# A change to a kernel

A Trainium2 kernel in raw Bass. Each change is traced through the code before it is run; then its result is given, and at the end why.

## The inputs

From the reference program:

~~~python
kernel_name = 'mk_gnn_resnorm_d1_gnn_r32_26100f'
_drawn_inputs = setup_inputs
def setup_inputs(seed: int=0):
    np.random.seed(seed)
    _w = jnp.asarray
    def _rec_inputs():
        import jax
        import jax.numpy as jnp
        _gk = jax.random.key(seed)
        x = -0.000202 + 1 * jax.random.normal(jax.random.fold_in(_gk, 1), (3125, 64), jnp.float32)
        _s = jax.random.randint(jax.random.fold_in(_gk, 2), (50000,), 0, 3125, jnp.int32)
        _d = jax.random.randint(jax.random.fold_in(_gk, 3), (50000,), 0, 3125, jnp.int32)
        _loop = jnp.arange(3125, dtype=jnp.int32)
        src = jnp.concatenate([_s, _d, _loop])
        dst = jnp.concatenate([_d, _s, _loop])
        _o = jnp.argsort(dst, stable=True)
        src = src[_o]
        dst = dst[_o]
        edge_attr_32 = -5.16925e-05 + 1.00005 * jax.random.normal(jax.random.fold_in(_gk, 12), (103125, 32), jnp.float32)
        return (x, src, dst, edge_attr_32)
    x, src, dst, edge_attr_32 = _rec_inputs()
    def _L0_gnn_setup():
        import jax, jax.numpy as jnp
        import numpy as np
        N_NODES = 3125
        N_EDGES = 100000
        EDGE_OUT = 32
        HID = 128
        NODE_OUT = 64
        N_GRAPHS = 16
        key = jax.random.key(seed)
        ks = jax.random.split(key, 9)
        x = jax.random.normal(ks[0], (N_NODES, 64), dtype=jnp.float32)
        edge_index = jax.random.randint(ks[1], (2, N_EDGES), 0, N_NODES, dtype=jnp.int64)
        edge_attr = jax.random.normal(ks[2], (N_EDGES, EDGE_OUT), dtype=jnp.float32)
        u = jax.random.normal(ks[3], (N_GRAPHS, 1), dtype=jnp.float32)
        batch = jnp.sort(jax.random.randint(ks[4], (N_NODES,), 0, N_GRAPHS, dtype=jnp.int64))
        d_in = 3 * EDGE_OUT + 1
        W1 = jax.random.normal(ks[5], (d_in, HID), dtype=jnp.float32) / np.sqrt(d_in)
        b1 = jnp.zeros((HID,), dtype=jnp.float32)
        W2 = jax.random.normal(ks[6], (HID, NODE_OUT), dtype=jnp.float32) / np.sqrt(HID)
        b2 = jnp.zeros((NODE_OUT,), dtype=jnp.float32)
        return {'x': x, 'edge_index': edge_index, 'edge_attr': edge_attr, 'u': u, 'batch': batch, 'W1': W1, 'b1': b1, 'W2': W2, 'b2': b2}
    _L0_gnn_all = _L0_gnn_setup()
    _L0_gnn_in = {k: v for k, v in _L0_gnn_all.items() if k in ('u', 'W1', 'b1', 'W2', 'b2')}
    del _L0_gnn_all
    return {'x': x, 'src': src, 'dst': dst, 'edge_attr_32': edge_attr_32, 'L0_gnn_u': _L0_gnn_in['u'], 'L0_gnn_W1': _L0_gnn_in['W1'], 'L0_gnn_b1': _L0_gnn_in['b1'], 'L0_gnn_W2': _L0_gnn_in['W2'], 'L0_gnn_b2': _L0_gnn_in['b2']}
def setup_inputs(seed=0):
    import zlib
    import numpy as np
    out = dict(_drawn_inputs(seed))
    spreads = {'L0_gnn_b1': (0.0, 0.278), 'L0_gnn_b2': (0.0, 0.1)}
    factors = {'L0_gnn_u': 2.897}
    for name, (base, spread) in spreads.items():
        noise = np.random.default_rng([zlib.crc32(name.encode()), seed]).standard_normal(out[name].shape)
        drawn = base * np.exp(spread * noise) if base else spread * noise
        out[name] = jnp.asarray(drawn.astype(out[name].dtype))
    for name, factor in factors.items():
        out[name] = (out[name] * factor).astype(out[name].dtype)
    return out
~~~

## The kernel

This version passes the check below. Parts that the changes do not touch are left out, as marked.

~~~python
import concourse.bass as bass
from concourse import mybir
from contextlib import ExitStack
F32 = mybir.dt.float32
BF16 = mybir.dt.bfloat16
F16 = mybir.dt.float16
I32 = mybir.dt.int32
U32 = mybir.dt.uint32
ALU = mybir.AluOpType
ACT = mybir.ActivationFunctionType
AX = mybir.AxisListType
P = 128
N_NODES = 3125
N_EDGES = 103125
FE = 32
FN = 64
FR = 2 * FE
HID = 128
LO = 33
HI = P - LO
BT = 8
GB = 10
HALF = GB // 2
GT = GB * BT
N_GROUPS = N_EDGES // (P * GT)
N_BATCH = N_GROUPS * GB
MAIN = N_GROUPS * GT
REST = N_EDGES - P * MAIN
REST_T = REST // P
TAIL = REST - P * REST_T
# ... lines 31 to 37 stand in the diff
NODE_J = N_NODES // NODE_P
CHUNK = 134
FMAX = 3.4028234663852886e38
ROUND = 12582912.0
EPS = 1e-5
RING_J = 5
FIRST_GROUP = [sum(PARTS[:s]) for s in range(NP_ + 1)]
M = [PARTS[s] * GT + (RT if s == NP_ - 1 else 0) for s in range(NP_)]
CHUNKS = []
for _m in M:
    _n = -(-_m // CHUNK)
    _step = -(-_m // _n)
# ... lines 50 to 64 stand in the diff
    ends_d = [nc.dram_tensor(f"ends_{s}", [HI * LO], F32, kind="Internal").ap() for s in range(NP_)]
    counts_d = [nc.dram_tensor(f"counts_{s}", [HI * LO], F32, kind="Internal").ap() for s in range(NP_)]
    def by_partition(a):
        return a.rearrange("(p n) -> p n", p=NODE_P)
    with ExitStack() as ctx:
        def sb(name, shape, dt=F32):
            return ctx.enter_context(nc.sbuf_tensor(name, shape, dt))
        def bank(name, dt=F32):
            return ctx.enter_context(nc.psum_tensor(name, [P, 512 if dt == F32 else 1024], dt))
        def sem(name):
            return ctx.enter_context(nc.semaphore(name))
# ... lines 76 to 81 left out
        row_f = sb("row_f", [P, 1])
# ... lines 83 to 86 left out
        before = sb("before", [P, P], BF16)
# ... lines 88 to 104 left out
        runs = sb("runs", [P, 2, LO, SLOT])
# ... lines 106 to 111 left out
        place = sb("place", [P, GB, BT], U32)
# ... lines 113 to 115 left out
        has_n = sb("has_n", [NODE_P, NP_, NODE_J])
        cap_n = sb("cap_n", [NODE_P, NP_, NODE_J])
# ... lines 118 to 120 left out
        at_n = sb("at_n", [NODE_P, NP_, NODE_J], U32)
        head_p = sb("head_p", [NODE_P, RING_J, P], BF16)
        head_c = sb("head_c", [NODE_P, RING_J, MMAX], BF16)
        same = sb("same", [P, MMAX])
        cap = sb("cap", [P, MMAX])
# ... lines 126 to 131 stand in the diff
        xs = sb("xs", [P, 2, CHUNK, FE])
        rs = sb("rs", [P, 2, CHUNK, FR])
        last = sb("last", [P, FR])
# ... lines 135 to 139 left out
        carry = sb("carry", [P, FR])
        mended = sb("mended", [P, NP_, FR])
        got = sb("got", [NODE_P, 2, NODE_J, FR])
        feat = sb("feat", [NODE_P, NODE_J, 3 * FE])
        cnt_all = sb("cnt_all", [NODE_P, NODE_J])
        cnt_1 = sb("cnt_1", [NODE_P, NODE_J])
        inv = sb("inv", [NODE_P, NODE_J])
        has_all = sb("has_all", [NODE_P, NODE_J])
# ... lines 148 to 150 left out
        b1_s = sb("b1_s", [HID, 1])
        bias1 = sb("bias1", [HID, 1])
        w2_s = sb("w2_s", [HID, FN])
        b2_s = sb("b2_s", [1, FN])
# ... lines 155 to 160 stand in the diff
        y = rs[0:NODE_P, 0, 0:NODE_J, :]
        sq = rs[0:NODE_P, 0, NODE_J:2 * NODE_J, :]
        o_s = rs[0:NODE_P, 0, 2 * NODE_J:3 * NODE_J, :]
        mean = sb("mean", [NODE_P, NODE_J])
        var = sb("var", [NODE_P, NODE_J])
        std = sb("std", [NODE_P, NODE_J])
        rstd = sb("rstd", [NODE_P, NODE_J])
        hot_tp = [bank(f"hot_tp{k}", BF16) for k in range(2)]
        match = [bank(f"match{k}") for k in range(2)]
        steps_p = bank("steps_p")
        entry_p = bank("entry_p")
        hist_p = bank("hist_p")
        misc_p = bank("misc_p")
# ... lines 174 to 196 left out
        picked_ready = sem("picked_ready")
# ... lines 198 to 209 left out
        rs_out = [sem(f"rs_out{k}") for k in range(2)]
# ... lines 211 to 213 left out
        carry_tr = sem("carry_tr")
        carry_ready = sem("carry_ready")
# ... lines 216 to 222 stand in the diff
        ft_p = sem("ft_p")
        ft_ready = sem("ft_ready")
        h_p = sem("h_p")
        h_ready = sem("h_ready")
# ... lines 227 to 232 stand in the diff
            return [p for p in PLAN if p[0] == kind]
        def batches(s):
            return FIRST_GROUP[s] * GB, FIRST_GROUP[s + 1] * GB, s == NP_ - 1
        class Steps:
            def __init__(self):
                self.n = 0
            def inc(self, ins):
                ins.then_inc(dve_step, 1)
                self.n = self.n + 1
            def wait(self, eng):
                eng.wait_ge(dve_step, self.n)
        block = ctx.enter_context(nc.Block())
        @block.sync
        def _(sp):
            sp.dma_start(key_i[:, 0:MAIN], src[0:P * MAIN].rearrange("(p t) -> p t", p=P)).then_inc(key_loaded, 16)
            sp.dma_start(key_i[:, MAIN:MAIN + REST_T],
                         src[P * MAIN:N_EDGES - TAIL].rearrange("(p t) -> p t", p=P)).then_inc(key_loaded, 16)
            sp.wait_ge(made, 1)
# ... lines 251 to 253 left out
            def load_rows(g):
                for h in range(2):
                    if not (isinstance(g, int) and g == 0):
                        sp.wait_ge(scattered, g * GB - GB + HALF * h + HALF)
# ... lines 258 to 266 left out
            sp.dma_start(b2_s[:, :], b2.rearrange("(a n) -> a n", a=1)).then_inc(w_loaded, 16)
            sp.dma_start(x_s[:, :, :].rearrange("p a b -> p (a b)"),
                         x.rearrange("(p j) f -> p (j f)", p=NODE_P)).then_inc(x_loaded, 16)
            def load_chunk(s, c):
                k = FIRST_CHUNK[s] + c
                if c == 0:
                    sp.wait_ge(scattered, batches(s)[1] + (s == NP_ - 1))
                    if s == NP_ - 1:
                        sp.wait_ge(pad_out, 16)
                if k >= 2:
                    sp.wait_ge(scanned, k - 1)
                a, b = CHUNKS[s][c]
                sp.dma_start(xs[:, k % 2, 0:b - a, :].rearrange("p a b -> p (a b)"),
                             sorted_d[s].rearrange("(p m) f -> p (m f)", p=P)[:, a * FE:b * FE]).then_inc(xs_in[k % 2], 16)
            for s in range(NP_):
# ... lines 282 to 287 left out
                if s == NP_ - 1:
                    sp.wait_ge(scattered, N_BATCH - GB + 1)
                    sp.dma_start(rows[:, 0, 0:REST_T, :].rearrange("p a b -> p (a b)"),
                                 edges[P * MAIN:N_EDGES - TAIL, :].rearrange("(p t) f -> p (t f)", p=P)).then_inc(rest_in, 16)
# ... lines 292 to 300 stand in the diff
            pool.iota(diff[:, :], pattern=[[1, P]], base=0, channel_multiplier=-1).then_inc(made, 1)
            pool.iota(ramp_i[:, :], pattern=[[1, 512]], base=0, channel_multiplier=0).then_inc(made, 1)
            pool.iota(row0[:, :], pattern=[[0, 1]], base=0, channel_multiplier=1).then_inc(made, 1)
            pool.iota(slot_i[:, :], pattern=[[0, LO], [1, SLOT]], base=0, channel_multiplier=0).then_inc(made, 1)
            def scatter_tile(s, slot, t, n, par):
                pool.indirect_dma_start(
                    out=sorted_d[s], out_offset=bass.IndirectOffsetOnAxis(ap=place[0:n, slot, t:t + 1], axis=0),
                    in_=rows[0:n, slot, t, :], in_offset=None).then_inc(scat[par], 16)
            def retire(b, par, only=None):
                pool.wait_ge(scat[par], (b - par) * (8 * BT) + 16 * BT if only is None else only)
                pool.sem_inc(scattered, 1)
            def scatter_group(s, g, at_start=False):
                for k in range(GB):
                    b = g * GB + k
                    pool.wait_ge(place_ready, b + 1)
                    if k % HALF == 0:
                        pool.wait_ge(rows_in[k // HALF], g * 16 + 16)
# ... lines 318 to 322 left out
            def mend_rows(s):
                k0, k1 = FIRST_CHUNK[s], FIRST_CHUNK[s + 1]
                pool.wait_ge(carry_ready, s + 1)
                for par in range(2):
                    n = len([k for k in range(k1) if k % 2 == par])
                    if n:
                        pool.wait_ge(rs_out[par], 16 * n)
# ... lines 330 to 336 stand in the diff
                    in_=mended[:, s, :], in_offset=None).then_inc(mend_out, 16)
            def fetch_nodes(s):
                pool.wait_ge(mend_out, 16 * (s + 1))
                if s >= 2:
                    pool.wait_ge(got_used, s - 1)
# ... lines 342 to 355 stand in the diff
                    pool.wait_ge(rest_in, 32)
                    for t in range(RT):
                        scatter_tile(NP_ - 1, 0, t, P if t < REST_T else TAIL, 0)
                    retire(N_BATCH - 1, 1)
# ... lines 360 to 367 stand in the diff
            def copy_batch(b, par, nt=BT):
                act.wait_ge(step_cnt, b + 1)
                if not (isinstance(b, int) and b < 2):
                    act.wait_ge(parts_ready, b - 1)
                nc.scalar.copy(steps[0:HI, par, :, 1:1 + nt],
                               steps_p[0:HI, 0:LO * BT].rearrange("p (l t) -> p l t", t=BT)[:, :, 0:nt]).then_inc(steps_ready, 1)
# ... lines 374 to 388 left out
            for step in PLAN:
                if step[0] == "count":
                    s = step[1]
# ... lines 392 to 397 stand in the diff
                    act.dma_start(end_n[:, s, :], by_partition(ends_d[s][0:N_NODES])).then_inc(table_in, 16)
                    act.dma_start(cnt_n[:, s, :], by_partition(counts_d[s][0:N_NODES])).then_inc(table_in, 16)
                elif step[0] == "place":
                    if not started:
                        started = True
                        copy_batch(0, 0)
                    def pair(b0, short_next=False):
# ... lines 405 to 412 stand in the diff
                    with act.Fori(first_b, last_b - 2 * short, 2) as b:
                        pair(b)
                    if short:
# ... lines 416 to 418 left out
                elif step[0] == "scan":
# ... lines 420 to 423 left out
                    act.dma_start(scanned_d[s].rearrange("(p m) f -> p (m f)", p=P)[:, a * FR:b * FR],
                                  rs[:, k % 2, 0:b - a, :].rearrange("p a b -> p (a b)")).then_inc(rs_out[k % 2], 16)
                elif step[0] == "carry" and step[1] == 0:
# ... lines 427 to 444 stand in the diff
                pe.wait_ge(c_hot, a + 1)
                for t in range(nt):
                    ins = nc.tensor.matmul(hist_p[0:HI, 0:LO], hot_c[:, par, t, 0:HI], hot_c[:, par, t, HI:P],
# ... lines 448 to 484 left out
            for step in PLAN:
                if step[0] == "count":
                    s = step[1]
                    a0, a1, short = batches(s)
# ... lines 489 to 506 left out
                    if s == NP_ - 1:
                        pe.wait_ge(w_loaded, 96)
                        pe.wait_ge(table_ready, NP_)
                        nc.tensor.matmul(hist_p[:, 200:201], w1_u[:, :], u_s[:, :], start=True, stop=True).then_inc(bias_p, 1)
                        nc.tensor.matmul(hist_p[0:NODE_P, 128:128 + FN], one_row[:, 0:NODE_P], b2_s[:, :],
                                         start=True, stop=True).then_inc(bias_p, 1)
                elif step[0] == "place":
                    if not started:
                        started = True
                        turn_batch(0, 0)
                    def pair(b0, short_next=False):
# ... lines 518 to 525 stand in the diff
                    with pe.Fori(first_b, last_b - 2 * short, 2) as b:
                        pair(b)
                    if short:
# ... lines 529 to 543 left out
                elif step[0] == "carry":
# ... lines 545 to 551 left out
                    pe.wait_ge(carried_ready, s + 1)
                    nc.tensor.transpose(misc_p[:, 3 * P:3 * P + FR], carried[:, :], ident[0:FR, 0:FR]).then_inc(carry_tr, 1)
# ... lines 554 to 574 stand in the diff
                    nc.tensor.matmul(match[q % 2][:, 0:n], w1_s[:, :], ft[:, q % 2, 0:n],
                                     start=True, stop=True).then_inc(h_p, 1)
                if k >= 2:
                    q = k - 2
# ... lines 579 to 585 stand in the diff
                                               start=True, stop=True)
                    ins.then_inc(y_p, 1)
        @block.vector
        def _(dve):
# ... lines 590 to 596 left out
            def count_batch(a, par, nt=BT):
                if not (isinstance(a, int) and a < 2):
                    dve.wait_ge(c_used, a - 1)
                one_hots(hot_c[:, par, :, :], a * BT, nt).then_inc(c_hot, 1)
            def hot_batch(b, par, nt=BT):
                if not (isinstance(b, int) and b < 2):
                    dve.wait_ge(hot_tr, b - 1)
                    dve.wait_ge(picked_ready, b - 1)
                one_hots(hot[:, par, :, :], b * BT, nt).then_inc(hot_ready, 1)
            BSTEPS = 4
            def place_batch(b, par, slot, n0, nt=BT, nxt=BT, ring_used=True):
                dve.wait_ge(steps_ready, b + 1)
                dve.wait_ge(dve_step, n0)
                v.tensor_copy(steps[0:HI, par, :, 0], runs[0:HI, 1 - par, :, SLOT - 1]).then_inc(dve_step, 1)
                dve.wait_ge(dve_step, n0 + 1)
                flat = lambda a: a[0:HI, par, :, :].rearrange("p a b -> p (a b)")
                v.tensor_tensor_scan(flat(runs), keep[0:HI, :], flat(steps), 0.0, ALU.mult, ALU.add).then_inc(dve_step, 1)
                dve.wait_ge(dve_step, n0 + 2)
                if not (isinstance(b, int) and b < 2):
                    dve.wait_ge(entry_ready, b - 1)
                v.tensor_copy(flat(part1), flat(runs)).then_inc(dve_step, 1)
                dve.wait_ge(dve_step, n0 + 3)
                v.tensor_tensor(flat(part2), flat(runs), flat(part1), ALU.subtract).then_inc(parts_ready, 1)
                if nxt:
                    hot_batch(b + 1, 1 - par, nxt)
                dve.wait_ge(entry_ready, b + 1)
                v.tensor_tensor(picked[:, 0:nt, :], entry_p[:, 0:nt * LO].rearrange("p (t l) -> p t l", l=LO),
                                hot[:, par, 0:nt, HI:P], ALU.mult).then_inc(picked_ready, 1)
                dve.wait_ge(picked_ready, b + 1)
                v.tensor_reduce(base[:, 0:nt], picked[:, 0:nt, :], AX.X, ALU.add).then_inc(dve_step, 1)
                dve.wait_ge(dve_step, n0 + 4)
                dve.wait_ge(rank_ready, b * 2 + 2)
                if ring_used:
                    dve.wait_ge(scattered, b - GB + 1)
                v.tensor_tensor(place[:, slot, 0:nt], base[:, 0:nt], rank[:, par, 0:nt], ALU.add).then_inc(place_ready, 1)
# ... lines 632 to 644 left out
            v.memset(runs[:, :, :, :], 0.0)
# ... lines 646 to 651 stand in the diff
            st.wait(dve)
            st.inc(v.tensor_scalar(hi_f[:, :], key_f[:, :], 1.0 / LO, 0.5 / LO - 0.5, ALU.mult, ALU.add))
            st.wait(dve)
            st.inc(v.tensor_scalar(hi_f[:, :], hi_f[:, :], ROUND, ROUND, ALU.add, ALU.subtract))
            st.wait(dve)
            v.tensor_copy(hi_b[:, :], hi_f[:, :])
            st.inc(v.scalar_tensor_tensor(lo_b[:, :], hi_f[:, :], -float(LO), key_f[:, :], ALU.mult, ALU.add))
            st.wait(dve)
            started = False
            rings = 0
            for step in PLAN:
                if step[0] == "count":
                    s = step[1]
                    a0, a1, short = batches(s)
# ... lines 666 to 680 left out
                    st.wait(dve)
                    st.inc(v.tensor_tensor_scan(incl[0:HI, :], ones_lo[0:HI, :], hist[0:HI, :], 0.0, ALU.mult, ALU.add))
                    st.wait(dve)
                    st.inc(v.tensor_copy(tot1[0:HI, :], incl[0:HI, LO - 1:LO]))
                    st.wait(dve)
                    v.tensor_tensor(tot2[0:HI, :], incl[0:HI, LO - 1:LO], tot1[0:HI, :], ALU.subtract).then_inc(hist_read, 1)
                    dve.wait_ge(offs_ready, s + 1)
                    st.inc(v.tensor_scalar(ends[0:HI, :], incl[0:HI, :], hist_p[0:HI, 64:65], None, ALU.add))
                    st.wait(dve)
                    v.tensor_tensor(starts[0:HI, s, :], ends[0:HI, :], hist[0:HI, :], ALU.subtract).then_inc(table_ready, 1)
                    dve.wait_ge(table_ready, s + 1)
                elif step[0] == "place":
# ... lines 693 to 725 stand in the diff
                elif step[0] == "heads":
# ... lines 727 to 732 left out
                    st.wait(dve)
                    st.inc(v.tensor_scalar(hp_n[:, :], beg_n[:, :], 1.0 / M[s], 0.5 / M[s] - 0.5, ALU.mult, ALU.add))
                    st.inc(v.tensor_scalar(cap_n[:, s, :], has_n[:, s, :], 2.0, 1.0, ALU.mult, ALU.subtract))
                    st.wait(dve)
                    st.inc(v.tensor_scalar(hp_n[:, :], hp_n[:, :], ROUND, ROUND, ALU.add, ALU.subtract))
                    st.inc(v.tensor_scalar(cap_n[:, s, :], cap_n[:, s, :], FMAX, None, ALU.mult))
                    st.wait(dve)
                    st.inc(v.scalar_tensor_tensor(hc_n[:, :], hp_n[:, :], -float(M[s]), beg_n[:, :], ALU.mult, ALU.add))
                    st.wait(dve)
                    st.inc(v.scalar_tensor_tensor(hp_n[:, :], has_n[:, s, :], -2.0 * P, hp_n[:, :], ALU.mult, ALU.add))
                    st.wait(dve)
                    st.inc(v.tensor_scalar(hp_n[:, :], hp_n[:, :], 2.0 * P, None, ALU.add))
                    st.wait(dve)
# ... lines 746 to 759 left out
                    st.wait(dve)
# ... lines 761 to 763 left out
                    st.wait(dve)
                    st.inc(v.tensor_reduce(first[:, :], far[:, 1:m], AX.X, ALU.min))
                    st.inc(v.tensor_scalar(cap[:, 0:m], same[:, 0:m], 2.0, 1.0, ALU.mult, ALU.subtract))
                    st.wait(dve)
                    st.inc(v.tensor_scalar(cap[:, 0:m], cap[:, 0:m], FMAX, None, ALU.mult))
# ... lines 769 to 775 stand in the diff
                    st.wait(dve)
                    st.inc(v.tensor_scalar(mend_at[:, s:s + 1], mend_f[:, :], -1.0, None, ALU.add))
                    st.wait(dve)
                elif step[0] == "scan":
# ... lines 780 to 784 left out
                    if k >= 2:
                        dve.wait_ge(rs_out[k % 2], 16 * (k // 2))
# ... lines 787 to 797 left out
                elif step[0] == "carry":
# ... lines 799 to 807 left out
                    st.wait(dve)
                    mx = slice(FE, FR)
                    for t in (link_a, link_b):
                        st.inc(v.tensor_scalar(t[mx, :], t[mx, :], 2.0, 1.0, ALU.mult, ALU.subtract))
                        st.wait(dve)
                        st.inc(v.tensor_scalar(t[mx, :], t[mx, :], FMAX, None, ALU.mult))
                        st.wait(dve)
# ... lines 815 to 818 left out
                    st.wait(dve)
# ... lines 820 to 822 left out
                    v.tensor_copy(carry[:, :], misc_p[:, 3 * P:3 * P + FR]).then_inc(carry_ready, 1)
                elif step[0] == "mend":
# ... lines 825 to 827 left out
                    v.tensor_tensor(mended[:, s, 0:FE], mended[:, s, 0:FE], carry[:, 0:FE], ALU.add)
# ... lines 829 to 835 stand in the diff
                    m_sum = a_sum if s == 0 else g[:, :, 0:FE]
                    m_max = a_max if s == 0 else g[:, :, FE:FR]
                    ins = v.tensor_tensor(m_sum, g[:, :, 0:FE], has_n[:, s, :].unsqueeze(2).to_broadcast(shape), ALU.mult)
# ... lines 839 to 841 left out
                    if s:
                        st.inc(ins)
                        st.wait(dve)
                        v.tensor_tensor(a_sum, a_sum, m_sum, ALU.add)
                        ins = v.tensor_tensor(a_max, a_max, m_max, ALU.max)
# ... lines 847 to 902 stand in the diff
    import concourse.bacc as _bacc
# ... lines 904 to 915 left out
~~~

## The check

Each version is built for the chip and then run in the instruction-level simulator with its race detector on. The run must end, and the outputs must be finite and agree with the reference within bounds. A version can fail by a data race, a semaphore race, a deadlock, NaN or inf, wrong values, a read of memory that it has not written, or a refusal by the build. The simulator fills memory that was never written with NaN and refuses most reads of bytes that still belong to an earlier tile. The race detector takes semaphore waits and drains, with what follows from them, as order. Queue order serves between TensorE's matmuls and transposes, except in the row-tile case below; on another engine it does not order a compute instruction's write after an earlier compute instruction's read, whatever the distance. It also counts as data races, when nothing orders them, two engines on one PSUM bank and 32-partition quadrant, reads included; two matmuls from different row tiles of one tiling mode into one bank and quadrant; and two Pool instructions in which different Q7 cores both read or both write the same 16 partitions, the cores being counted from each operand's start partition. A wait on an engine's compute instruction covers its earlier compute instructions. Most reads of SBUF or PSUM bytes last written under another tensor's name are refused, padding included.

## Change 1, to the kernel above

~~~diff
--- before.py
+++ after.py
@@ -31,7 +31,7 @@
 RT = REST_T + (TAIL > 0)
 TILES = MAIN + RT
 PAD = P * RT - REST
-PARTS = [1, 5, 4]
+PARTS = [2, 5, 3]
 NP_ = len(PARTS)
 SLOT = BT + 1
 NODE_P = 125
@@ -50,15 +50,18 @@
     CHUNKS.append([(c * _step, min((c + 1) * _step, _m)) for c in range(_n)])
 FIRST_CHUNK = [sum(len(c) for c in CHUNKS[:s]) for s in range(NP_ + 1)]
 MMAX = max(M)
-PLAN = [("count", 0), ("place", 0, 1), ("count", 1), ("load", 0), ("place", 1, 2),
-        ("heads", 0), ("scan", 0, 0), ("carry", 0), ("place", 2, 3), ("mend", 0),
-        ("load", 1), ("place", 3, 4), ("fetched", 0), ("count", 2), ("place", 4, 6), ("place", 6, 7),
-        ("heads", 1), ("scan", 1, 0), ("scan", 1, 1), ("scan", 1, 2), ("carry", 1),
-        ("place", 7, 8), ("load", 2), ("place", 8, 9), ("mend", 1), ("place", 9, 10), ("rest",), ("fetched", 1),
-        ("heads", 2), ("scan", 2, 0), ("scan", 2, 1), ("scan", 2, 2), ("carry", 2), ("mend", 2), ("fetched", 2)]
-POOL_PLAN = [("scatter", 0, 1), ("scatter", 1, 2), ("mend", 0), ("scatter", 2, 3), ("fetch", 0),
-             ("scatter", 3, 6), ("scatter", 6, 8), ("mend", 1), ("scatter", 8, 9), ("fetch", 1),
-             ("scatter", 9, 10), ("rest",), ("mend", 2), ("fetch", 2)]
+PLAN = [("count", 0), ("place", 0, 10), ("count", 1), ("load", 0), ("place", 10, 15),
+        ("heads", 0), ("scan", 0, 0), ("scan", 0, 1), ("carry", 0), ("place", 15, 20), ("mend", 0),
+        ("load", 1), ("place", 20, 30), ("count", 2), ("place", 30, 35), ("place", 35, 40),
+        ("heads", 1), ("scan", 1, 0), ("place", 40, 42), ("scan", 1, 1), ("place", 42, 45),
+        ("scan", 1, 2), ("carry", 1), ("place", 45, 46), ("load", 2), ("place", 46, 47), ("mend", 1),
+        ("place", 47, 50), ("rest",), ("heads", 2), ("scan", 2, 0), ("fetched", 0), ("scan", 2, 1), ("carry", 2),
+        ("fetched", 1), ("mend", 2)]
+POOL_PLAN = [("scatter", 0, 2), ("scatter", 2, 3), ("mend", 0), ("scatter", 3, 4), ("put", 0),
+             ("scatter", 4, 7), ("scatter", 7, 9), ("mend", 1), ("scatter", 9, 10),
+             ("rest",), ("put", 1), ("fetch", 0), ("fetch", 1), ("mend", 2), ("put", 2), ("fetch", 2)]
+for _s, _c in enumerate(CHUNKS):
+    assert [p[2] for p in PLAN if p[:2] == ("scan", _s)] == list(range(len(_c)))
 def gnn_kernel(nc, x, src, edges, u, w1, b1, w2, b2, out):
     sorted_d = [nc.dram_tensor(f"sorted_{s}", [P * M[s], FE], F32, kind="Internal").ap() for s in range(NP_)]
     scanned_d = [nc.dram_tensor(f"scanned_{s}", [P * M[s], FR], F32, kind="Internal").ap() for s in range(NP_)]
@@ -126,6 +129,7 @@
         far = sb("far", [P, MMAX])
         first = sb("first", [P, 1])
         mend_f = sb("mend_f", [P, 1])
+        limit = sb("limit", [P, NP_])
         mend_at = sb("mend_at", [P, NP_], U32)
         whole = sb("whole", [P, 1])
         links = sb("links", [P, 2, FR], BF16)
@@ -155,6 +159,7 @@
         one_row = sb("one_row", [1, P])
         x_s = sb("x_s", [NODE_P, NODE_J, FN])
         COLS = 4 * NODE_P
+        NB = -(-NODE_J // 4)
         blocks = [(j, min(j + 4, NODE_J)) for j in range(0, NODE_J, 4)]
         ft = xs[:, :, :, :].rearrange("p a b c -> p (a b c)")[0:3 * FE, 0:2 * COLS].rearrange("p (a b) -> p a b", a=2)
         ht = xs[:, :, :, :].rearrange("p a b c -> p (a b c)")[:, 2 * COLS:4 * COLS].rearrange("p (a b) -> p a b", a=2)
@@ -216,7 +221,8 @@
         mend_in = sem("mend_in")
         mend_done = sem("mend_done")
         mend_out = sem("mend_out")
-        fetch_in = sem("fetch_in")
+        fetch_in = [sem(f"fetch_in{s}") for s in range(NP_ - 1)]
+        fetch_last = [sem(f"fetch_last{k}") for k in range(len(range(0, NODE_J, 4)))]
         got_used = sem("got_used")
         bias_p = sem("bias_p")
         feat_ready = sem("feat_ready")
@@ -227,6 +233,8 @@
         y_p = sem("y_p")
         var_ready = sem("var_ready")
         std_ready = sem("std_ready")
+        centred = sem("centred")
+        sq_ready = sem("sq_ready")
         o_ready = sem("o_ready")
         out_done = sem("out_done")
         def runs_of(kind):
@@ -292,9 +300,12 @@
                     sp.dma_start(rows[0:TAIL, 0, REST_T, :], edges[N_EDGES - TAIL:N_EDGES, :]).then_inc(rest_in, 16)
                 for c in range(len(CHUNKS[s])):
                     load_chunk(s, c)
-            sp.wait_ge(o_ready, 1)
-            sp.dma_start(out.rearrange("(p j) f -> p (j f)", p=NODE_P), o_s.rearrange("p a b -> p (a b)")).then_inc(out_done, 16)
-            sp.wait_ge(out_done, 16)
+            cuts = [0, NB - 2, NB]
+            for k in range(2):
+                a, b = blocks[cuts[k]][0], blocks[cuts[k + 1] - 1][1]
+                sp.wait_ge(o_ready, cuts[k + 1])
+                sp.dma_start(out.rearrange("(p j) f -> p j f", p=NODE_P)[:, a:b, :], o_s[:, a:b, :]).then_inc(out_done, 16)
+            sp.wait_ge(out_done, 32)
         @block.gpsimd
         def _(pool):
             pool.memset(key_i[:, TILES - 1:TILES], N_NODES).then_inc(made, 1)
@@ -330,7 +341,7 @@
                 pool.indirect_dma_start(
                     out=mended[:, s, :], out_offset=None, in_=scanned_d[s],
                     in_offset=bass.IndirectOffsetOnAxis(ap=mend_at[:, s:s + 1], axis=0)).then_inc(mend_in, 16)
-            def unmend_rows(s):
+            def put_rows(s):
                 pool.wait_ge(mend_done, s + 1)
                 pool.indirect_dma_start(
                     out=scanned_d[s], out_offset=bass.IndirectOffsetOnAxis(ap=mend_at[:, s:s + 1], axis=0),
@@ -342,14 +353,15 @@
                 for j in range(NODE_J):
                     pool.indirect_dma_start(
                         out=got[:, s % 2, j, :], out_offset=None, in_=scanned_d[s],
-                        in_offset=bass.IndirectOffsetOnAxis(ap=at_n[:, s, j:j + 1], axis=0)).then_inc(fetch_in, 16)
+                        in_offset=bass.IndirectOffsetOnAxis(ap=at_n[:, s, j:j + 1], axis=0)).then_inc(
+                            fetch_last[j // 4] if s == NP_ - 1 else fetch_in[s], 16)
             for step in POOL_PLAN:
                 if step[0] == "scatter":
                     part = max(s for s in range(NP_) if FIRST_GROUP[s] <= step[1])
                     if step[1] == 0:
                         scatter_group(part, 0, at_start=True)
-                    else:
-                        with pool.Fori(step[1], step[2]) as g:
+                    if step[2] > 1:
+                        with pool.Fori(max(step[1], 1), step[2]) as g:
                             scatter_group(part, g)
                 elif step[0] == "rest":
                     pool.wait_ge(place_ready, N_BATCH + 1)
@@ -360,8 +372,9 @@
                     retire(N_BATCH, 0, only=(N_BATCH // 2) * 16 * BT + 16 * RT)
                 elif step[0] == "mend":
                     mend_rows(step[1])
+                elif step[0] == "put":
+                    put_rows(step[1])
                 elif step[0] == "fetch":
-                    unmend_rows(step[1])
                     fetch_nodes(step[1])
         @block.scalar
         def _(act):
@@ -392,6 +405,9 @@
                     act.wait_ge(table_ready, s + 1)
                     act.dma_start(ends_d[s].rearrange("(p n) -> p n", p=HI), ends[0:HI, :]).then_inc(table_out, 16)
                     act.dma_start(counts_d[s].rearrange("(p n) -> p n", p=HI), hist[0:HI, :]).then_inc(table_out, 16)
+                    if s == NP_ - 1:
+                        act.wait_ge(bias_p, 2)
+                        nc.scalar.activation(bias1[:, :], hist_p[:, 200:201], ACT.Identity, bias=b1_s[:, 0:1]).then_inc(h_ready, 1)
                 elif step[0] == "load":
                     s = step[1]
                     act.wait_ge(table_out, 32 * (s + 1))
@@ -405,8 +421,8 @@
                         for par in range(2):
                             rank_batch(b0 + par, par)
                             copy_batch(b0 + par + 1, 1 - par, RT if short_next and par else BT)
-                    first_b, last_b = step[1] * GB, step[2] * GB
-                    if step[1] == 0:
+                    first_b, last_b = 2 * step[1], 2 * step[2]
+                    if first_b == 0:
                         pair(0)
                         first_b = 2
                     short = last_b == N_BATCH
@@ -427,18 +443,30 @@
                     act.wait_ge(const_ready, 1)
                     act.dma_start(sorted_d[NP_ - 1][P * M[NP_ - 1] - PAD:P * M[NP_ - 1], :],
                                   ramp32[0:PAD, 0:FE]).then_inc(pad_out, 16)
-            act.wait_ge(bias_p, 1)
-            nc.scalar.activation(bias1[:, :], hist_p[:, 200:201], ACT.Identity, bias=b1_s[:, 0:1]).then_inc(h_ready, 1)
-            act.wait_ge(h_ready, 1)
-            for k, (a, b) in enumerate(blocks):
-                act.wait_ge(h_p, k + 1)
-                if k >= 2:
-                    act.wait_ge(y_p, k - 1)
-                n = (b - a) * NODE_P
-                nc.scalar.activation(ht[:, k % 2, 0:n], match[k % 2][:, 0:n], ACT.Relu,
-                                     bias=bias1[:, 0:1]).then_inc(h_ready, 1)
-            act.wait_ge(var_ready, 1)
-            nc.scalar.activation(std[:, :], var[:, :], ACT.Sqrt).then_inc(std_ready, 1)
+            for k in range(NB + 3):
+                if k < NB:
+                    a, b = blocks[k]
+                    n = (b - a) * NODE_P
+                    act.wait_ge(ft_p, k + 1)
+                    if k >= 2:
+                        act.wait_ge(h_p, k - 1)
+                    nc.scalar.copy(ft[:, k % 2, 0:n], [misc_p, hist_p][k % 2][0:3 * FE, 0:n]).then_inc(ft_ready, 1)
+                if 0 <= k - 1 < NB:
+                    q = k - 1
+                    n = (blocks[q][1] - blocks[q][0]) * NODE_P
+                    act.wait_ge(h_p, q + 1)
+                    if q >= 2:
+                        act.wait_ge(y_p, q - 1)
+                    nc.scalar.activation(ht[:, q % 2, 0:n], match[q % 2][:, 0:n], ACT.Relu,
+                                         bias=bias1[:, 0:1]).then_inc(h_ready, 1)
+                if 0 <= k - 2 < NB:
+                    a, b = blocks[k - 2]
+                    act.wait_ge(centred, k - 1)
+                    nc.scalar.activation(sq[:, a:b, :], y[:, a:b, :], ACT.Square).then_inc(sq_ready, 1)
+                if 0 <= k - 3 < NB:
+                    a, b = blocks[k - 3]
+                    act.wait_ge(var_ready, k - 2)
+                    nc.scalar.activation(std[:, a:b], var[:, a:b], ACT.Sqrt).then_inc(std_ready, 1)
         @block.tensor
         def _(pe):
             def count_batch(a, par, nt, first, final):
@@ -518,8 +546,8 @@
                         for par in range(2):
                             match_batch(b0 + par, par)
                             turn_batch(b0 + par + 1, 1 - par, RT if short_next and par else BT)
-                    first_b, last_b = step[1] * GB, step[2] * GB
-                    if step[1] == 0:
+                    first_b, last_b = 2 * step[1], 2 * step[2]
+                    if first_b == 0:
                         pair(0)
                         first_b = 2
                     short = last_b == N_BATCH
@@ -554,21 +582,19 @@
             pe.wait_ge(carry_ready, NP_)
             pe.wait_ge(h_ready, 1)
             y_banks = [steps_p, entry_p]
-            for k in range(len(blocks) + 2):
-                if k < len(blocks):
+            for k in range(NB + 2):
+                if k < NB:
                     a, b = blocks[k]
-                    if k == 0:
-                        pe.wait_ge(feat_ready, 1)
+                    pe.wait_ge(feat_ready, k + 1)
                     if k >= 2:
                         pe.wait_ge(ft_ready, k - 1)
                     for j in range(a, b):
                         ins = nc.tensor.transpose([misc_p, hist_p][k % 2][0:3 * FE, (j - a) * NODE_P:(j - a + 1) * NODE_P],
                                                   feat[:, j, :], ident[0:NODE_P, 0:NODE_P])
                     ins.then_inc(ft_p, 1)
-                if 1 <= k <= len(blocks):
+                if 1 <= k <= NB:
                     q = k - 1
-                    a, b = blocks[q]
-                    n = (b - a) * NODE_P
+                    n = (blocks[q][1] - blocks[q][0]) * NODE_P
                     pe.wait_ge(ft_ready, q + 1)
                     if q >= 2:
                         pe.wait_ge(h_ready, q)
@@ -579,7 +605,7 @@
                     a, b = blocks[q]
                     pe.wait_ge(h_ready, q + 2)
                     if q >= 2:
-                        pe.wait_ge(picked_ready, N_BATCH + 1 + q - 1)
+                        pe.wait_ge(centred, q - 1)
                     for j in range(a, b):
                         ins = nc.tensor.matmul(y_banks[q % 2][0:NODE_P, (j - a) * FN:(j - a + 1) * FN],
                                                ht[:, q % 2, (j - a) * NODE_P:(j - a + 1) * NODE_P], w2_s[:, :],
@@ -646,6 +672,12 @@
             st.inc(v.memset(cnt_all[:, :], 0.0))
             st.wait(dve)
             v.tensor_scalar(before[:, :], before[:, :], -4.0, None, ALU.add).then_inc(const_ready, 1)
+            for s in range(NP_):
+                if s < NP_ - 1:
+                    v.memset(limit[:, s:s + 1], float(M[s]))
+            st.inc(v.tensor_scalar(limit[:, NP_ - 1:NP_], row_f[:, :], float(P - 1), -float(PAD), ALU.is_equal, ALU.mult))
+            st.wait(dve)
+            st.inc(v.tensor_scalar(limit[:, NP_ - 1:NP_], limit[:, NP_ - 1:NP_], float(M[NP_ - 1]), None, ALU.add))
             dve.wait_ge(key_loaded, 32)
             dve.wait_ge(key_tail, 16)
             st.inc(v.tensor_copy(key_f[:, :], key_i[:, :]))
@@ -693,33 +725,34 @@
                     if not started:
                         started = True
                         hot_batch(0, 0)
-                    g_first, g_last = step[1], step[2]
-                    if g_first in FIRST_GROUP:
-                        st.inc(v.tensor_copy(runs[0:HI, 1, :, SLOT - 1], starts[0:HI, FIRST_GROUP.index(g_first), :]))
-                    n_base = st.n
-                    if g_first == 0:
-                        for b in range(2):
-                            place_batch(b, b, b, n_base + BSTEPS * b, ring_used=False)
-                        with dve.Fori(1, HALF) as k:
-                            for par in range(2):
-                                place_batch(k * 2 + par, par, k * 2 + par, k * (2 * BSTEPS) + (n_base + BSTEPS * par),
-                                            ring_used=False)
-                        g_first = 1
-                        n_base += GB * BSTEPS
-                    short = g_last == N_GROUPS
-                    if g_first < g_last:
-                        assert not short or g_last - g_first == 1
-                        with dve.Fori(g_first, g_last) as g:
-                            with dve.Fori(0, HALF - short) as k:
-                                for par in range(2):
-                                    place_batch(g * GB + k * 2 + par, par, k * 2 + par,
-                                                g * (GB * BSTEPS) + k * (2 * BSTEPS) + (n_base + BSTEPS * (par - g_first * GB)))
-                        if short:
-                            for par in range(2):
-                                k = GB - 2 + par
-                                place_batch(N_BATCH - GB + k, par, k, n_base + BSTEPS * k, nxt=RT if par else BT)
-                        n_base += (g_last - g_first) * GB * BSTEPS
-                    st.n = n_base
+                    q, q_last = step[1], step[2]
+                    if q % HALF == 0 and q // HALF in FIRST_GROUP:
+                        st.inc(v.tensor_copy(runs[0:HI, 1, :, SLOT - 1], starts[0:HI, FIRST_GROUP.index(q // HALF), :]))
+                    def place_pair(g, k, n0, short_next=False):
+                        for par in range(2):
+                            place_batch(g * GB + k * 2 + par, par, k * 2 + par, n0 + BSTEPS * par,
+                                        nxt=RT if short_next and par else BT, ring_used=not (isinstance(g, int) and g == 0))
+                    if q == 0:
+                        place_pair(0, 0, st.n)
+                        q, st.n = 1, st.n + 2 * BSTEPS
+                    short = q_last == N_BATCH // 2
+                    q_loops = q_last - short
+                    while q < q_loops:
+                        g, k = q // HALF, q % HALF
+                        if k == 0 and q_loops - q >= HALF:
+                            n = (q_loops - q) // HALF
+                            with dve.Fori(g, g + n) as gg:
+                                with dve.Fori(0, HALF) as kk:
+                                    place_pair(gg, kk, gg * (2 * HALF * BSTEPS) + kk * (2 * BSTEPS) + (st.n - g * 2 * HALF * BSTEPS))
+                            n *= HALF
+                        else:
+                            n = min(HALF - k, q_loops - q)
+                            with dve.Fori(k, k + n) as kk:
+                                place_pair(g, kk, kk * (2 * BSTEPS) + (st.n - k * 2 * BSTEPS))
+                        q, st.n = q + n, st.n + 2 * BSTEPS * n
+                    if short:
+                        place_pair(N_GROUPS - 1, HALF - 1, st.n, short_next=True)
+                        st.n += 2 * BSTEPS
                 elif step[0] == "rest":
                     place_batch(N_BATCH, 0, 0, st.n, RT, 0)
                     st.n += BSTEPS
@@ -769,7 +802,7 @@
                     st.inc(v.tensor_scalar(whole[:, :], first[:, :], 0.5, None, ALU.is_gt))
                     st.inc(v.tensor_scalar(mend_f[:, :], first[:, :], float(MMAX), None, ALU.add))
                     st.wait(dve)
-                    st.inc(v.tensor_scalar(mend_f[:, :], mend_f[:, :], float(m), None, ALU.min))
+                    st.inc(v.tensor_tensor(mend_f[:, :], mend_f[:, :], limit[:, s:s + 1], ALU.min))
                     st.inc(v.tensor_tensor(links[:, 1, :], links[:, 0, :], whole[:, 0:1].to_broadcast([P, FR]), ALU.mult))
                     st.wait(dve)
                     st.inc(v.scalar_tensor_tensor(mend_f[:, :], row_f[:, :], float(m), mend_f[:, :], ALU.mult, ALU.add))
@@ -829,7 +862,7 @@
                     v.tensor_tensor(mended[:, s, FE:FR], mended[:, s, FE:FR], carry[:, FE:FR], ALU.max).then_inc(mend_done, 1)
                 elif step[0] == "fetched":
                     s = step[1]
-                    dve.wait_ge(fetch_in, 16 * NODE_J * (s + 1))
+                    dve.wait_ge(fetch_in[s], 16 * NODE_J)
                     shape = [NODE_P, NODE_J, FE]
                     g = got[:, s % 2, :, :]
                     a_sum, a_max = feat[:, :, 0:FE], feat[:, :, FE:2 * FE]
@@ -847,56 +880,61 @@
                     ins.then_inc(got_used, 1)
                     dve.wait_ge(got_used, s + 1)
                     if s == NP_ - 2:
+                        st.inc(v.tensor_scalar(cnt_1[:, :], cnt_all[:, :], 1.0, None, ALU.max))
+                        st.inc(v.tensor_scalar(has_all[:, :], cnt_all[:, :], 1.0, None, ALU.min))
+                        st.wait(dve)
+                        st.inc(v.reciprocal(inv[:, :], cnt_1[:, :]))
+                        for par in range(2):
+                            dve.wait_ge(rs_out[par], 16 * len([k for k in range(FIRST_CHUNK[-1]) if k % 2 == par]))
                         dve.wait_ge(bias_p, 2)
+                        dve.wait_ge(h_ready, 1)
                         dve.wait_ge(x_loaded, 16)
                         st.inc(v.tensor_tensor(x_s[:, :, :], x_s[:, :, :],
                                                hist_p[0:NODE_P, 128:128 + FN].unsqueeze(1).to_broadcast([NODE_P, NODE_J, FN]),
                                                ALU.add))
-            shape = [NODE_P, NODE_J, FE]
-            st.inc(v.tensor_scalar(cnt_1[:, :], cnt_all[:, :], 1.0, None, ALU.max))
-            st.inc(v.tensor_scalar(has_all[:, :], cnt_all[:, :], 1.0, None, ALU.min))
-            st.wait(dve)
-            st.inc(v.reciprocal(inv[:, :], cnt_1[:, :]))
-            st.wait(dve)
-            st.inc(v.tensor_tensor(feat[:, :, 2 * FE:3 * FE], feat[:, :, 0:FE], inv[:, :].unsqueeze(2).to_broadcast(shape), ALU.mult))
-            v.tensor_tensor(feat[:, :, FE:2 * FE], feat[:, :, FE:2 * FE], has_all[:, :].unsqueeze(2).to_broadcast(shape),
-                            ALU.mult).then_inc(feat_ready, 1)
-            y_banks = [steps_p, entry_p]
-            for par in range(2):
-                dve.wait_ge(rs_out[par], 16 * len([k for k in range(FIRST_CHUNK[-1]) if k % 2 == par]))
-            def add_block(q):
-                a, b = blocks[q]
-                dve.wait_ge(y_p, q + 1)
-                v.tensor_tensor(y[:, a:b, :], x_s[:, a:b, :],
-                                y_banks[q % 2][0:NODE_P, 0:(b - a) * FN].rearrange("p (a b) -> p a b", b=FN),
-                                ALU.add).then_inc(picked_ready, 1)
-            for k, (a, b) in enumerate(blocks):
-                n = (b - a) * NODE_P
-                dve.wait_ge(ft_p, k + 1)
-                if k >= 2:
-                    dve.wait_ge(h_p, k - 1)
-                v.tensor_copy(ft[:, k % 2, 0:n], [misc_p, hist_p][k % 2][0:3 * FE, 0:n]).then_inc(ft_ready, 1)
-                if k >= 2:
-                    add_block(k - 2)
-            for q in range(len(blocks) - 2, len(blocks)):
-                add_block(q)
-            dve.wait_ge(picked_ready, N_BATCH + 1 + len(blocks))
-            full_shape = [NODE_P, NODE_J, FN]
-            st.inc(v.tensor_reduce(mean[:, :], y, AX.X, ALU.add))
-            st.wait(dve)
-            st.inc(v.tensor_scalar(mean[:, :], mean[:, :], 1.0 / FN, None, ALU.mult))
-            st.wait(dve)
-            st.inc(v.tensor_tensor(y, y, mean[:, :].unsqueeze(2).to_broadcast(full_shape), ALU.subtract))
-            st.wait(dve)
-            st.inc(v.tensor_tensor(sq, y, y, ALU.mult))
-            st.wait(dve)
-            st.inc(v.tensor_reduce(var[:, :], sq, AX.X, ALU.add))
-            st.wait(dve)
-            v.tensor_scalar(var[:, :], var[:, :], 1.0 / FN, EPS, ALU.mult, ALU.add).then_inc(var_ready, 1)
-            dve.wait_ge(std_ready, 1)
-            st.inc(v.reciprocal(rstd[:, :], std[:, :]))
-            st.wait(dve)
-            v.tensor_tensor(o_s, y, rstd[:, :].unsqueeze(2).to_broadcast(full_shape), ALU.mult).then_inc(o_ready, 1)
+            for k in range(NB + 4):
+                if k < NB:
+                    a, b = blocks[k]
+                    sh = [NODE_P, b - a, FE]
+                    s = NP_ - 1
+                    g = got[:, s % 2, a:b, :]
+                    wide = lambda t: t[:, a:b].unsqueeze(2).to_broadcast(sh)
+                    dve.wait_ge(fetch_last[k], 16 * (b - a))
+                    st.inc(v.tensor_tensor(g[:, :, 0:FE], g[:, :, 0:FE], wide(has_n[:, s, :]), ALU.mult))
+                    st.inc(v.tensor_tensor(g[:, :, FE:FR], g[:, :, FE:FR], wide(cap_n[:, s, :]), ALU.min))
+                    st.wait(dve)
+                    st.inc(v.tensor_tensor(feat[:, a:b, 0:FE], feat[:, a:b, 0:FE], g[:, :, 0:FE], ALU.add))
+                    st.inc(v.tensor_tensor(feat[:, a:b, FE:2 * FE], feat[:, a:b, FE:2 * FE], g[:, :, FE:FR], ALU.max))
+                    st.wait(dve)
+                    v.tensor_tensor(feat[:, a:b, 2 * FE:3 * FE], feat[:, a:b, 0:FE], wide(inv), ALU.mult)
+                    v.tensor_tensor(feat[:, a:b, FE:2 * FE], feat[:, a:b, FE:2 * FE], wide(has_all), ALU.mult).then_inc(feat_ready, 1)
+                if 0 <= k - 2 < NB:
+                    q = k - 2
+                    a, b = blocks[q]
+                    dve.wait_ge(y_p, q + 1)
+                    st.inc(v.tensor_tensor(y[:, a:b, :], x_s[:, a:b, :],
+                                           [steps_p, entry_p][q % 2][0:NODE_P, 0:(b - a) * FN].rearrange("p (a b) -> p a b", b=FN),
+                                           ALU.add))
+                    st.wait(dve)
+                    st.inc(v.tensor_reduce(mean[:, a:b], y[:, a:b, :], AX.X, ALU.add))
+                    st.wait(dve)
+                    v.scalar_tensor_tensor(y[:, a:b, :], mean[:, a:b].unsqueeze(2).to_broadcast([NODE_P, b - a, FN]), -1.0 / FN,
+                                           y[:, a:b, :], ALU.mult, ALU.add).then_inc(centred, 1)
+                if 0 <= k - 3 < NB:
+                    a, b = blocks[k - 3]
+                    dve.wait_ge(sq_ready, k - 2)
+                    st.inc(v.tensor_reduce(var[:, a:b], sq[:, a:b, :], AX.X, ALU.add))
+                    st.wait(dve)
+                    v.tensor_scalar(var[:, a:b], var[:, a:b], 1.0 / FN, EPS, ALU.mult, ALU.add).then_inc(var_ready, 1)
+                if 0 <= k - 4 < NB:
+                    q = k - 4
+                    a, b = blocks[q]
+                    dve.wait_ge(std_ready, q + 1)
+                    st.inc(v.reciprocal(rstd[:, a:b], std[:, a:b]))
+                    dve.wait_ge(centred, q + 1)
+                    st.wait(dve)
+                    v.tensor_tensor(o_s[:, a:b, :], y[:, a:b, :], rstd[:, a:b].unsqueeze(2).to_broadcast([NODE_P, b - a, FN]),
+                                    ALU.mult).then_inc(o_ready, 1)
 _INS = ["x", "src", "edge_attr_32", "L0_gnn_u", "L0_gnn_W1", "L0_gnn_b1", "L0_gnn_W2", "L0_gnn_b2"]
 def kernel(**inputs):
     import numpy as _np
~~~

### Trace

1. Hunks in order.
 - `PARTS` becomes [2,5,3]: M = [160, 400, 246], FIRST_GROUP = [0,2,7,10], chunks 2+3+2, FIRST_CHUNK = [0,2,5,7], MMAX still 400.
 - `PLAN` counts pairs of batches; `POOL_PLAN` splits "fetch" into "put" and "fetch".
 - New tensor `limit`; `NB` = 7.
 - `fetch_in` becomes a list, with new semaphores `fetch_last`, `centred`, `sq_ready`.
 - SP writes `out` in two DMAs.
 - Pool: `put_rows`, a new scatter loop, separate dispatch.
 - Act: `bias1` moves to the last count; the tail adds the ft copy, Square and per-block Sqrt.
 - PE: pair units, `feat_ready` per block, `centred` in place of `picked_ready`.
 - DVE: `limit` setup, pair loops, `limit` in heads, waits in "fetched", a pipelined tail on `rs`, `got`, `feat`.

2. DVE placement. For `("place", 0, 10)`, `place_pair(0, 0, st.n)` does batches 0 and 1, then q = 1. With g = 0, k = 1, n = 4, `Fori(1, 5)` has n0 = kk*8 + st.n - 8, equal to st.n at kk = 1. Then q = 5 gives `Fori(1, 2)` over `Fori(0, 5)`, with n0 = gg*40 + kk*8 + st.n - 40, again st.n at entry. Middle: (42,45) gives g = 8, k = 2, n = 3, batches 84 to 89. Last: (47,50) gives q_loops = 49, `Fori(2, 4)`, then the pair of batches 98 and 99 with `nxt=RT` for the odd one. `place_batch` increments `dve_step` four times, matching BSTEPS. Starts load at q = 0, 10, 35, groups 0, 2, 7, after counts 0, 1, 2. Act and PE run `Fori(94, 98, 2)` at the end, the same batches. The counts agree.

3. Can the ring deadlock? Pool stops at mend 0 after group 2. DVE reaches carry 0 after batches 20 to 29, needing at most `scattered` 20. Chunk 0 also needs 20. After mend 0, Pool takes group 3 while DVE places 30 to 39. Pool's put 0 waits for `mend_done` 1, which DVE reaches after those batches. Later, batch 89 needs `scattered` 80. If retirement lags by one batch, Pool needs group 8's first half, whose load waits for 80 - 10 + 5 = 75. SP's chunk k = 4 waits for `scanned` 3, met by ("scan",1,0). The SP row-loading lines between parts are left out, so that much is unseen. No cycle appears in the printed lines.

4. `limit`: columns 0 and 1 are memset to 160 and 400. Column 2 is (row == 127) * -43, then + 246 after `st.wait`: 203 on row 127 and 246 elsewhere. Real rows of the last partition end at 203. The `tensor_tensor` min takes two [P,1] SBUF operands, which is legal, and long precedes nothing unordered, since heads wait on later `dve_step` values. The producer of `row_f` is in left-out lines.

5. Early `bias1`: Act waits for `bias_p` 2, so both PE writes into `hist_p` are done. The DVE read of columns 128:192 now waits for `h_ready` 1, so two engines do not meet in that bank. The Relu reads `bias1` after `h_p` 1, and PE issues that matmul after `pe.wait_ge(h_ready, 1)`. This closes without the removed self-wait.

6. Tail, PSUM and aliases. `ft` and `ht` lie in `xs`. Act's first write follows `ft_p` 1, PE's transpose follows `feat_ready` 1, and DVE sends that after every scan. `y`, `sq` and `o_s` lie in `rs`; DVE waits for `rs_out` totals 64 and 48 (4 and 3 chunks) in fetched 1, after scan (2,1). The h matmul q waits for `h_ready` q, which is Relu q-2 plus the bias. A y matmul q waits for `centred` q-1, which covers the DVE read of bank q-2. Block 0: centred 1, Square, `sq_ready` 1, `var_ready` 1, `std_ready` 1, o_s. Block 6 has one j and count 7 throughout. Output cuts are j 0:20 at `o_ready` 5 and 20:25 at 7, then 32 on `out_done`, the total of both DMAs. These close.

7. Fetch semaphores. Fetch 0 and fetch 1 may be in flight together, but each has its own `fetch_in[s]`, waited for at the full 400. The last part uses one semaphore per block: 64 for four tiles, 16 for the last. Fetch 2 reuses `got[:, 0]` after `got_used` 1, sent by fetched 0, before DVE needs mend 2. No race or cycle here.

8. `mend_in`: DVE needs the first 16 before `mend_done` 1, Pool passes put 0's wait on it, and only then issues mend 1. The increments are ordered.

9. `mend_out`: is the same true? `put_rows(s)` waits for `mend_done` s+1 and issues an indirect DMA with `.then_inc(mend_out, 16)`. `fetch_nodes(s)` begins with `pool.wait_ge(mend_out, 16 * (s + 1))`. Before the change the put was at once followed by this wait, so put 0 had landed before put 1 was issued. Now the order is put 0, scatter 4 to 6, scatter 7 to 8, mend 1, scatter 9, rest, put 1, fetch 0. The first wait on `mend_out`, at 16, is in fetch 0, after put 1 is issued.

10. Does something between them wait for put 0? The scatters wait for `place_ready`, `rows_in`, `rest_in` and `scat`, mend 1 for `carry_ready` and `rs_out`, put 1 for `mend_done` 2. None of these comes from put 0's completion. `mended[:, s, :]`, `mend_at` and `scanned_d[s]` are separate for each s, so no reuse calls for a wait either. A few scatter and DVE mend lines are left out; the printed ones give no edge. The wait for 16 can therefore be met by put 1's increments, or by a mix of the two. The Trainium skill's page on DMA says that with two DMAs in flight on one semaphore the later one's completions can fill the count, and that being on one queue does not order their writes.

11. Consequence: fetch 0 could read `scanned_d[0]` before put 0's write has landed. The root is a wait that different increments can meet. The time between the puts makes real values probably right, but a detector that takes order from waits has none here. Fetch 1 waits for 32, both puts, and is sound; put 2 follows that wait.

12. Ranking: placement arithmetic, aliases and the tail close. The one fault is `mend_out`, shared by puts 0 and 1 with an intermediate threshold. It is met at fetch 0, before any output. The forecast is a semaphore race; the same gap seen as a data race on `scanned_d[0]` is second. A pass would need a detector that accepts one queue's DMAs as ordered.

Verdict before the run: it fails with a semaphore race (chance of passing: 22 in 100).

### Result

The version passed the check.

## Why change 1 passed

A near version failed with a semaphore race:

~~~text
SemaphoreRace: DVE (I-7951) waits for semaphore $149 fetch_in >= 400, which can be met by Pool (I-2330) (incremented it to 16), Pool (I-2333) (incremented it to 32), Pool (I-2336) (incremented it to 48), Pool (I-2339) (incremented it to 64), Pool (I-2342) (incremented it to 80), Pool (I-2345) (incremented it to 96), Pool (I-2348) (incremented it to 112), Pool (I-2351) (incremented it to 128), Pool (I-2354) (incremented it to 144), Pool (I-2357) (incremented it to 160), Pool (I-2360) (incremented it to 176), Pool (I-2363) (incremented it to 192), Pool (I-2366) (incremented it to 208), Pool (I-2369) (incremented it to 224), Pool (I-2372) (incremented it to 240), Pool (I-2375) (incremented it t [cut]
~~~

From that version to this one (the hunks that bear on the fault; 3 others are left out):

~~~diff
--- before.py
+++ after.py
@@ -222,5 +222,5 @@
         mend_done = sem("mend_done")
         mend_out = sem("mend_out")
-        fetch_in = sem("fetch_in")
+        fetch_in = [sem(f"fetch_in{s}") for s in range(NP_ - 1)]
         fetch_last = [sem(f"fetch_last{k}") for k in range(len(range(0, NODE_J, 4)))]
         got_used = sem("got_used")
@@ -355,5 +355,5 @@
                         out=got[:, s % 2, j, :], out_offset=None, in_=scanned_d[s],
                         in_offset=bass.IndirectOffsetOnAxis(ap=at_n[:, s, j:j + 1], axis=0)).then_inc(
-                            fetch_last[j // 4] if s == NP_ - 1 else fetch_in, 16)
+                            fetch_last[j // 4] if s == NP_ - 1 else fetch_in[s], 16)
             for step in POOL_PLAN:
                 if step[0] == "scatter":
@@ -863,5 +863,5 @@
                 elif step[0] == "fetched":
                     s = step[1]
-                    dve.wait_ge(fetch_in, 16 * NODE_J * (s + 1))
+                    dve.wait_ge(fetch_in[s], 16 * NODE_J)
                     shape = [NODE_P, NODE_J, FE]
                     g = got[:, s % 2, :, :]
~~~

The riskiest place is the gap between fetch 0 and fetch 1. `POOL_PLAN` has `("fetch", 0), ("fetch", 1)`, and the only wait between them is `mend_out` at 32, on puts issued earlier. The near version counted both groups of 25 DMAs on one `fetch_in`, and DVE waited for 400 = 25 × 16. The list of increments in the message is cut; likely it goes on to fetch 1's. Here `fetch_in[s]` gives each group its own count, and `16 * NODE_J` is that count's total.

`mend_out` is shared too, but put 0 has landed before put 1 is issued. Scatters of groups 4 to 9 follow put 0 on Pool's queue, and "rest" waits for the whole `scat` count: `retire(N_BATCH, 0, only=(N_BATCH // 2) * 16 * BT + 16 * RT)`. The check states that a wait on an engine's compute instruction covers its earlier compute instructions; the puts and scatters are DMAs. The Trainium skill's DMA page gives the chip's side: all 16 engines post a SWDGE increment, each landing only after that engine's earlier writes. So the wait for 16 at fetch 0 is already met by put 0 alone. The deciding rule comes from that page, and the pass agrees with it; no chip run was made.

The trace in hindsight. Step 10 went wrong. It found that the scatters wait on `scat` and mend 1 on other semaphores, then concluded "None of these comes from put 0's completion". It looked only for a wait on `mend_out` itself and did not ask what a wait on a later Pool DMA covers. The DMA page's rule that each engine's increment lands only after that engine's earlier writes, `retire`'s `pool.wait_ge(scat[par], ...)`, and the plan's `("rest",), ("put", 1)` point to it before any run.

Step 10's "can therefore be met by put 1's increments" and step 11's stale read of `scanned_d[0]` fall with it. The cited skill warning concerns DMAs both in flight; puts 0 and 1 never are. Step 11's claim that only the time between the puts protects them is also false.

Step 7 was right and names the per-part semaphores that separate this version from the near one. Step 12's one fault, `mend_out`, and its second suggestion, a data race on `scanned_d[0]`, are not in the passing version. Its last sentence is false too: the pass does not need one queue's DMAs to be ordered by the queue alone, since Pool waits for later scatters before it issues put 1.

To carry over. When a reordered plan puts two DMAs on one semaphore with no direct wait between them, check whether the issuer waits for the full count of a later DMA on the same Pool queue before issuing the second. If it does, as the scatters do here, the first has landed; if the two follow back to back, as the fetches do, and a wait counts only the first, give each its own count or make the issuer wait for the first's full count before it issues the second.
